# Two graph layers: tensor-product messages, then GIN messages, with scatter-add

A Trainium2 kernel in raw Bass, and a series of changes to it. Each change is traced through the code, then its result is given.

Edges are laid out as 392 tiles of 128, handled as 14 bodies of 14 tile pairs, once per layer. The gpsimd engine gathers source rows into `gather_ring` and adds summed messages to the node table by indirect DMA, while the sync engine loads indices into `src_ring` and stores gathered rows to `fetched`. The vector and scalar engines normalise rows and build masks and messages; the tensor engine spreads destinations, transposes, applies the mixing weights in layer 1, and sums messages with equal destination within a pair. Between the layers a dense pass over `x1` writes the base of `out`. Explicit semaphores, counted per pair, per half body or per DMA and separate for each layer, order all engines.

## The inputs

The reference program's inputs, by name, type and shape:

~~~text
x: float32 [100000, 32]
src: int32 [50000]
dst: int32 [50000]
edge_attr_3: float32 [50000, 3]
edge_attr_32: float32 [50000, 32]
edge_attr_5: float32 [50000, 5]
edge_weight1: float32 [50000, 1]
L0_gnn_W: float32 [6, 8, 8]
L1_gnn_eps: float32 [1]
~~~

## The kernel

This version passes the check below.

~~~python
import math
from contextlib import ExitStack
import numpy as np
import concourse.bass as bass
import concourse.mybir as mybir
P = 128
NODES, FEAT, EDGES = 100000, 32, 50000
MULT = 8
SPH = 9
EPS_LN = 1e-5
PAIRS_PER_CHUNK = 7
CHUNK = 2 * PAIRS_PER_CHUNK
CHUNKS_PER_BODY = 2
BODY = CHUNK * CHUNKS_PER_BODY
BODY_PAIRS = BODY // 2
BODIES = -(-EDGES // (P * BODY))
TILES = BODIES * BODY
PAIRS = TILES // 2
SPARE = NODES
PAD_DST = NODES + 2 * P
DENSE_ROWS = 56
DENSE_STEPS = 2 * -(-(PAD_DST + 1) // (2 * P * DENSE_ROWS))
ROWS_PER_PART = DENSE_STEPS * DENSE_ROWS
TABLE = P * ROWS_PER_PART
AHEAD = {1: 2, 2: 6}
COMBOS = [(0, 0, 0), (0, 1, 1), (1, 0, 1), (1, 1, 0), (1, 1, 1), (2, 1, 1)]
def clebsch_gordan():
    f = math.factorial
    def coefficient(j1, m1, j2, m2, j3, m3):
        if m3 != m1 + m2:
            return 0.0
        low = max(0, j2 - j3 - m1, j1 + m2 - j3)
        high = min(j1 + j2 - j3, j1 - m1, j2 + m2)
        pref = (2 * j3 + 1) * f(j3 + j1 - j2) * f(j3 - j1 + j2) * f(j1 + j2 - j3) / f(j1 + j2 + j3 + 1)
        pref *= f(j3 + m3) * f(j3 - m3) * f(j1 - m1) * f(j1 + m1) * f(j2 - m2) * f(j2 + m2)
        s = 0.0
        for v in range(low, high + 1):
            s += (-1) ** v / (f(v) * f(j1 + j2 - j3 - v) * f(j1 - m1 - v) * f(j2 + m2 - v)
                              * f(j3 - j2 + m1 + v) * f(j3 - j1 - m2 + v))
        return math.sqrt(pref) * s
    def su2(l1, l2, l3):
        c = np.zeros((2 * l1 + 1, 2 * l2 + 1, 2 * l3 + 1), dtype=np.complex128)
        for m1 in range(-l1, l1 + 1):
            for m2 in range(-l2, l2 + 1):
                if -l3 <= m1 + m2 <= l3:
                    c[m1 + l1, m2 + l2, m1 + m2 + l3] = coefficient(l1, m1, l2, m2, l3, m1 + m2)
        return c
    def real_basis(l):
        q = np.zeros((2 * l + 1, 2 * l + 1), dtype=np.complex128)
        for m in range(-l, 0):
            q[l + m, l + abs(m)] = 1 / np.sqrt(2)
            q[l + m, l - abs(m)] = -1j / np.sqrt(2)
        q[l, l] = 1.0
        for m in range(1, l + 1):
            q[l + m, l + abs(m)] = (-1) ** m / np.sqrt(2)
            q[l + m, l - abs(m)] = 1j * (-1) ** m / np.sqrt(2)
        return (-1j) ** l * q
    out = {}
    for l1, l2, l3 in COMBOS:
        c = np.einsum("ij,kl,mn,ikn->jlm", real_basis(l1), real_basis(l2),
                      np.conj(real_basis(l3)).T, su2(l1, l2, l3)).real
        out[l1, l2, l3] = (c / np.linalg.norm(c)).astype(np.float32)
    return out
def channel(f):
    return (0, f, 0) if f < MULT else (1, (f - MULT) // 3, (f - MULT) % 3)
def cg_table():
    cg = clebsch_gordan()
    sph = [(0, 0)] + [(1, i) for i in range(3)] + [(2, i) for i in range(5)]
    table = np.zeros((FEAT, FEAT, SPH), np.float32)
    for fi in range(FEAT):
        ln, _, j = channel(fi)
        for fo in range(FEAT):
            lo, _, k = channel(fo)
            for s, (le, i) in enumerate(sph):
                if (le, ln, lo) in cg:
                    table[fi, fo, s] = cg[le, ln, lo][i, j, k]
    return table.reshape(FEAT, FEAT * SPH)
W_BLOCKS = [(0, 3), (1, 1), (2, 4), (5, 5)]
def build(nc, x, src, dst, sh, edge_feat, cg, w_rows, eps, x1, out):
    fp32, i32 = mybir.dt.float32, mybir.dt.int32
    ALU, ACT, AX = mybir.AluOpType, mybir.ActivationFunctionType, mybir.AxisListType
    OUTS = FEAT * SPH
    ds = bass.ds
    with ExitStack() as ctx:
        def sb(name, shape, dt=fp32):
            return ctx.enter_context(nc.sbuf_tensor(name, shape, dt))
        def ps(name, shape):
            return ctx.enter_context(nc.psum_tensor(name, shape, fp32))
        def sem(name):
            return ctx.enter_context(nc.semaphore(name))
        sh_all = sb("sh_all", [P, TILES * SPH])
        edge_all = sb("edge_all", [P, TILES * FEAT])
        dst_int = sb("dst_int", [P, TILES], i32)
        dst_all = sb("dst_all", [P, TILES])
        off_spare = sb("off_spare", [P, TILES])
        row_all = sb("row_all", [P, TILES], i32)
        fetched = sb("fetched", [P, TILES * FEAT])
        ident = sb("ident", [P, P])
        earlier = sb("earlier", [P, 3 * P])
        spare_int = sb("spare_int", [P, 2], i32)
        spare = sb("spare", [P, 2])
        cg_sb = sb("cg_sb", [2 * FEAT, OUTS])
        w_sb = sb("w_sb", [2 * FEAT, len(W_BLOCKS) * MULT])
        mix = sb("mix", [2 * FEAT, OUTS])
        ln_eps = sb("ln_eps", [P, 1])
        gin_scale = sb("gin_scale", [P, 1])
        src_ring = sb("src_ring", [P, BODY], i32)
        gather_ring = sb("gather_ring", [P, BODY, FEAT])
        dst_ring = sb("dst_ring", [P, BODY])
        row_ring = sb("row_ring", [P, BODY], i32)
        sum_ring = sb("sum_ring", [P, BODY, FEAT])
        h_ring = sb("h_ring", [P, BODY, FEAT])
        hT = sb("hT", [2 * FEAT, 2, P])
        same = sb("same", [P, 2, 2, 2 * P])
        msg = sb("msg", [P, 2, 2, FEAT])
        prod = sb("prod", [P, 2, FEAT, SPH])
        junk = sb("junk", [P, 3 * P])
        earlier_n = sb("earlier_n", [P, 2])
        shift = sb("shift", [P, 2])
        ln_sum = sb("ln_sum", [P, CHUNK])
        centred = sb("centred", [P, CHUNK, FEAT])
        square = sb("square", [P, CHUNK, FEAT])
        ln_var = sb("ln_var", [P, CHUNK])
        ln_std = sb("ln_std", [P, CHUNK])
        ln_rstd = sb("ln_rstd", [P, CHUNK])
        normed = sb("normed", [P, CHUNK, FEAT])
        D = DENSE_ROWS
        dx = sb("dx", [P, 2, D, FEAT])
        d_out = sb("d_out", [P, 2, D, FEAT])
        d_cen = sb("d_cen", [P, D, FEAT])
        d_sq = sb("d_sq", [P, D, FEAT])
        d_h = sb("d_h", [P, D, FEAT])
        d_sum = sb("d_sum", [P, D])
        d_var = sb("d_var", [P, D])
        d_std = sb("d_std", [P, D])
        d_rstd = sb("d_rstd", [P, D])
        dstT = [ps(f"dstT{i}", [P, 512]) for i in range(2)]
        hT_ps = ps("hT_ps", [P, 512])
        y = [ps(f"y{i}", [P, 2, 512]) for i in range(2)]
        total = ps("total", [P, 512])
        edges_in = sem("edges_in")
        feat_in = sem("feat_in")
        x1_copied = sem("x1_copied")
        masks_ready = sem("masks_ready")
        consts_step = sem("consts_step")
        consts_ready = sem("consts_ready")
        dst_ready = sem("dst_ready")
        names = ["added", "dstT_ready", "hT_ready", "hT_copied", "y_ready", "y_used", "same_ready",
                 "earlier_ready", "shift_ready", "msg_ready", "total_ready", "total_copied",
                 "ring_dst_ready", "summed", "centred_ready", "square_ready", "var_ready", "std_ready",
                 "rstd_ready", "normed_ready", "chunk_ready", "unrelued", "src0", "src1",
                 "gathered0", "gathered1", "fetched0", "fetched1", "rows_ready", "gather_begun", "add_begun"]
        S = {layer: {n: sem(f"l{layer}_{n}") for n in names} for layer in (1, 2)}
        dn = {n: sem("dense_" + n) for n in ["in0", "in1", "summed", "centred", "square", "var", "std",
                                              "rstd", "h", "out", "stored0", "stored1"]}
        block = ctx.enter_context(nc.Block())
        def wait(eng, s, value):
            if isinstance(value, int) and value <= 0:
                return
            eng.wait_ge(s, value)
        def add_landed(i, pair):
            if isinstance(i, int) and i * BODY_PAIRS + pair < 0:
                return 0
            return i * BODY_PAIRS + pair + 2
        def bodies(eng, body):
            body(0)
            with eng.Fori(1, BODIES) as i:
                body(i)
        def cols(i, k, n, width=1):
            return ds(i * (BODY * width) + k * width, n * width)
        @block.sync
        def _(sp):
            def fetch(layer):
                s = S[layer]
                src_sem = [s["src0"], s["src1"]]
                fetched_sem = [s["fetched0"], s["fetched1"]]
                gathered = [s["gathered0"], s["gathered1"]]
                sp.dma_start(src_ring[:, 0:CHUNK], src[:, 0:CHUNK]).then_inc(src_sem[0], 16)
                with sp.Fori(0, BODIES) as i:
                    for h in range(2):
                        nxt = 1 - h
                        sp.wait_ge(s["gather_begun"], i * 2 + h + 1)
                        sp.dma_start(src_ring[:, nxt * CHUNK:(nxt + 1) * CHUNK],
                                     src[:, cols(i, (h + 1) * CHUNK, CHUNK)]).then_inc(src_sem[nxt], 16)
                        sp.wait_ge(gathered[h], i * (16 * CHUNK) + 16 * CHUNK)
                        sp.dma_start(fetched[:, cols(i, h * CHUNK, CHUNK, FEAT)],
                                     gather_ring[:, h * CHUNK:(h + 1) * CHUNK, :].rearrange("p t f -> p (t f)"))\
                            .then_inc(fetched_sem[h], 16)
                sp.wait_ge(src_sem[0], 16 * (BODIES + 1))
            sp.dma_start(dst_int[:, :], dst).then_inc(edges_in, 16)
            sp.dma_start(cg_sb[0:FEAT, :], cg).then_inc(edges_in, 16)
            sp.dma_start(cg_sb[FEAT:2 * FEAT, :], cg).then_inc(edges_in, 16)
            sp.dma_start(w_sb[:, :], w_rows).then_inc(edges_in, 16)
            sp.dma_start(gin_scale[:, :], eps.to_broadcast([P, 1])).then_inc(edges_in, 16)
            sp.dma_start(sh_all[:, :], sh).then_inc(edges_in, 16)
            sp.dma_start(x1.rearrange("(a b) f -> a (b f)", a=1024),
                         x.rearrange("(a b) f -> a (b f)", a=1024)).then_inc(x1_copied, 16)
            fetch(1)
            sp.dma_start(edge_all[:, :], edge_feat).then_inc(feat_in, 16)
            fetch(2)
        @block.gpsimd
        def _(pool):
            def gather(layer, table, i, h, k):
                s = S[layer]
                t = h * CHUNK + k
                if k == 0:
                    pool.wait_ge(s[f"src{h}"], i * 16 + 16)
                    pool.wait_ge(s[f"fetched{h}"], i * 16)
                    pool.sem_inc(s["gather_begun"], 1)
                pool.indirect_dma_start(gather_ring[:, t, :], None, table,
                                        bass.IndirectOffsetOnAxis(src_ring[:, t:t + 1], 0))\
                    .then_inc(s[f"gathered{h}"], 16)
            def add(layer, table, i, pair):
                s = S[layer]
                pool.wait_ge(s["total_copied"], i * BODY_PAIRS + pair + 1)
                pool.wait_ge(s["added"], i * (32 * BODY_PAIRS) + 32 * pair)
                pool.sem_inc(s["add_begun"], 1)
                for t in (2 * pair, 2 * pair + 1):
                    pool.indirect_dma_start(table, bass.IndirectOffsetOnAxis(row_ring[:, t:t + 1], 0),
                                            sum_ring[:, t, :], None, compute_op=ALU.add)\
                        .then_inc(s["added"], 16)
            def layer_dmas(layer, source, target, wait_for_target):
                ahead = AHEAD[layer]
                with pool.Fori(0, ahead) as i:
                    for t in range(BODY):
                        gather(layer, source, i, t // CHUNK, t % CHUNK)
                wait_for_target()
                with pool.Fori(ahead, BODIES) as i:
                    for pair in range(BODY_PAIRS):
                        for t in (2 * pair, 2 * pair + 1):
                            gather(layer, source, i, t // CHUNK, t % CHUNK)
                        add(layer, target, i - ahead, pair)
                with pool.Fori(BODIES - ahead, BODIES) as i:
                    for pair in range(BODY_PAIRS):
                        add(layer, target, i, pair)
                pool.wait_ge(S[layer]["added"], 32 * PAIRS)
            nc.gpsimd.memset(ident[:, :], 0.0).then_inc(masks_ready, 1)
            nc.gpsimd.memset(earlier[:, :], 1.0).then_inc(masks_ready, 1)
            nc.gpsimd.iota(spare_int[:, :], pattern=[[P, 2]], base=SPARE, channel_multiplier=1)\
                .then_inc(masks_ready, 1)
            pool.wait_ge(masks_ready, 3)
            nc.gpsimd.affine_select(out=ident[:, :], in_=ident[:, :], compare_op=ALU.not_equal, fill=1.0,
                                    base=0, pattern=[[-1, P]], channel_multiplier=1).then_inc(masks_ready, 1)
            for at in (0, 2 * P):
                nc.gpsimd.affine_select(out=earlier[:, at:at + P], in_=earlier[:, at:at + P],
                                        compare_op=ALU.is_gt, fill=0.0, base=0, pattern=[[-1, P]],
                                        channel_multiplier=1).then_inc(masks_ready, 1)
            layer_dmas(1, x, x1, lambda: pool.wait_ge(x1_copied, 16))
            pool.wait_ge(S[1]["fetched0"], 16 * BODIES)
            pool.wait_ge(S[1]["fetched1"], 16 * BODIES)
            def dense_stored():
                pool.wait_ge(dn["stored0"], 16 * (DENSE_STEPS // 2))
                pool.wait_ge(dn["stored1"], 16 * (DENSE_STEPS // 2))
            layer_dmas(2, x1, out, dense_stored)
        @block.scalar
        def _(act):
            def ring_dst(layer, i, h):
                s = S[layer]
                wait(act, s["dstT_ready"], i * BODY_PAIRS + (h - 1) * PAIRS_PER_CHUNK)
                nc.scalar.activation(dst_ring[:, h * CHUNK:(h + 1) * CHUNK],
                                     dst_all[:, cols(i, h * CHUNK, CHUNK)], ACT.Copy)\
                    .then_inc(s["ring_dst_ready"], 1)
            def norm_square(layer, i, h):
                s = S[layer]
                act.wait_ge(s["centred_ready"], i * 2 + h + 1)
                nc.scalar.activation(square[:, :, :], centred[:, :, :], ACT.Square).then_inc(s["square_ready"], 1)
            def norm_std(layer, i, h):
                s = S[layer]
                act.wait_ge(s["var_ready"], i * 2 + h + 1)
                nc.scalar.activation(ln_std[:, :], ln_var[:, :], ACT.Sqrt, bias=ln_eps[:, :],
                                     scale=1.0 / FEAT).then_inc(s["std_ready"], 1)
            def copy_total(layer, i, pair):
                s = S[layer]
                act.wait_ge(s["total_ready"], i * BODY_PAIRS + pair + 1)
                wait(act, s["add_begun"], add_landed(i, pair - BODY_PAIRS))
                nc.scalar.activation(sum_ring[:, 2 * pair:2 * pair + 2, :],
                                     total[:, 0:2 * FEAT].rearrange("p (a f) -> p a f", a=2),
                                     ACT.Copy).then_inc(s["total_copied"], 1)
            def copy_hT(i, pair):
                s = S[1]
                act.wait_ge(s["hT_ready"], i * BODY_PAIRS + pair + 1)
                wait(act, s["y_ready"], i * BODY_PAIRS + pair - 1)
                slot = pair % 2
                nc.scalar.activation(hT[:, slot, :], hT_ps[0:2 * FEAT, 0:P], ACT.Copy)\
                    .then_inc(s["hT_copied"], 1)
            act.wait_ge(consts_ready, 1)
            act.wait_ge(dst_ready, 1)
            def layer1(i):
                ring_dst(1, i, 0)
                norm_square(1, i, 0)
                norm_std(1, i, 0)
                for pair in range(BODY_PAIRS):
                    if pair == 3:
                        ring_dst(1, i, 1)
                        norm_square(1, i, 1)
                        norm_std(1, i, 1)
                    copy_hT(i, pair)
                    if pair:
                        copy_total(1, i, pair - 1)
                copy_total(1, i, BODY_PAIRS - 1)
            bodies(act, layer1)
            act.wait_ge(S[1]["added"], 32 * PAIRS)
            x1_rows = x1.rearrange("(p r) f -> p (r f)", p=P)
            out_rows = out.rearrange("(p r) f -> p (r f)", p=P)
            def dense_load(i, h):
                act.dma_start(dx[:, h, :, :].rearrange("p r f -> p (r f)"),
                              x1_rows[:, ds(i * (2 * D * FEAT) + h * D * FEAT, D * FEAT)])\
                    .then_inc(dn[f"in{h}"], 16)
            dense_load(0, 0)
            dense_load(0, 1)
            def dense(i, last=False):
                for h in range(2):
                    act.wait_ge(dn["centred"], i * 2 + h + 1)
                    nc.scalar.activation(d_sq[:, :, :], d_cen[:, :, :], ACT.Square).then_inc(dn["square"], 1)
                    act.wait_ge(dn["var"], i * 2 + h + 1)
                    nc.scalar.activation(d_std[:, :], d_var[:, :], ACT.Sqrt, bias=ln_eps[:, :],
                                         scale=1.0 / FEAT).then_inc(dn["std"], 1)
                    act.wait_ge(dn["out"], i * 2 + h + 1)
                    act.dma_start(out_rows[:, ds(i * (2 * D * FEAT) + h * D * FEAT, D * FEAT)],
                                  d_out[:, h, :, :].rearrange("p r f -> p (r f)")).then_inc(dn[f"stored{h}"], 16)
                    if not last:
                        dense_load(i + 1, h)
            with act.Fori(0, DENSE_STEPS // 2 - 1) as i:
                dense(i)
            dense(DENSE_STEPS // 2 - 1, last=True)
            act.wait_ge(S[1]["dstT_ready"], PAIRS)
            def relu_message(i, h):
                s = S[2]
                act.wait_ge(s["unrelued"], i * 2 + h + 1)
                wait(act, s["total_ready"], i * BODY_PAIRS + (h - 1) * PAIRS_PER_CHUNK)
                nc.scalar.activation(h_ring[:, h * CHUNK:(h + 1) * CHUNK, :], normed[:, :, :], ACT.Relu)\
                    .then_inc(s["chunk_ready"], 1)
            def layer2(i):
                for h in range(2):
                    ring_dst(2, i, h)
                    norm_square(2, i, h)
                    norm_std(2, i, h)
                    relu_message(i, h)
                    for pair in range(h * PAIRS_PER_CHUNK, (h + 1) * PAIRS_PER_CHUNK):
                        copy_total(2, i, pair)
            bodies(act, layer2)
        @block.vector
        def _(dve):
            bc = lambda ap, shape: ap.to_broadcast(shape)
            nc.vector.memset(ln_eps[:, :], EPS_LN).then_inc(consts_step, 1)
            dve.wait_ge(edges_in, 16 * 6)
            dve.wait_ge(masks_ready, 6)
            cg_v = cg_sb[:, :].rearrange("p (g s) -> p g s", s=SPH)
            mix_v = mix[:, :].rearrange("p (g s) -> p g s", s=SPH)
            w_v = w_sb[:, :].rearrange("p (b o) -> p b o", b=len(W_BLOCKS))
            nc.vector.tensor_tensor(mix_v[:, 0:MULT, :], cg_v[:, 0:MULT, :],
                                    w_v[:, 0, :].unsqueeze(2).to_broadcast([2 * FEAT, MULT, SPH]), ALU.mult)\
                .then_inc(consts_step, 1)
            for blk, s0, s1 in ((1, 0, 1), (2, 1, 4), (3, 4, 9)):
                for k in range(3):
                    nc.vector.tensor_tensor(
                        mix_v[:, MULT + k:FEAT:3, s0:s1], cg_v[:, MULT + k:FEAT:3, s0:s1],
                        w_v[:, blk, :].unsqueeze(2).to_broadcast([2 * FEAT, MULT, s1 - s0]), ALU.mult)\
                        .then_inc(consts_step, 1)
            nc.vector.tensor_copy(dst_all[:, :], dst_int[:, :]).then_inc(consts_step, 1)
            nc.vector.tensor_copy(spare[:, :], spare_int[:, :]).then_inc(consts_step, 1)
            nc.vector.tensor_scalar(gin_scale[:, :], gin_scale[:, :], 1.0, None, ALU.add).then_inc(consts_step, 1)
            dve.wait_ge(consts_step, 14)
            for b in range(2):
                last = nc.vector.tensor_scalar(off_spare[:, b:TILES:2], dst_all[:, b:TILES:2],
                                               spare[:, b:b + 1], None, ALU.subtract)
                last.then_inc(consts_step, 1)
            dve.wait_ge(consts_step, 16)
            dve.sem_inc(consts_ready, 1)
            dve.sem_inc(dst_ready, 1)
            def normalise(layer, i, h):
                s = S[layer]
                c1 = i * 2 + h + 1
                rows = fetched[:, cols(i, h * CHUNK, CHUNK, FEAT)].rearrange("p (t f) -> p t f", f=FEAT)
                wide = [P, CHUNK, FEAT]
                dve.wait_ge(s[f"fetched{h}"], i * 16 + 16)
                nc.vector.tensor_reduce(ln_sum[:, :], rows, axis=AX.X, op=ALU.add).then_inc(s["summed"], 1)
                dve.wait_ge(s["summed"], c1)
                nc.vector.scalar_tensor_tensor(out=centred[:, :, :], in0=ln_sum[:, :].unsqueeze(2).to_broadcast(wide),
                                               scalar=-1.0 / FEAT, in1=rows, op0=ALU.mult, op1=ALU.add)\
                    .then_inc(s["centred_ready"], 1)
                dve.wait_ge(s["square_ready"], c1)
                nc.vector.tensor_reduce(ln_var[:, :], square[:, :, :], axis=AX.X, op=ALU.add)\
                    .then_inc(s["var_ready"], 1)
                dve.wait_ge(s["std_ready"], c1)
                nc.vector.reciprocal(ln_rstd[:, :], ln_std[:, :]).then_inc(s["rstd_ready"], 1)
                dve.wait_ge(s["rstd_ready"], c1)
                if layer == 1:
                    wait(dve, s["hT_ready"], i * BODY_PAIRS + (h - 1) * PAIRS_PER_CHUNK)
                    to, done = h_ring[:, h * CHUNK:(h + 1) * CHUNK, :], s["chunk_ready"]
                else:
                    if not (isinstance(i, int) and i == 0 and h == 0):
                        dve.wait_ge(s["chunk_ready"], c1 - 1)
                    to, done = normed[:, :, :], s["normed_ready"]
                nc.vector.scalar_tensor_tensor(out=to, in0=centred[:, :, :], scalar=0.0,
                                               in1=ln_rstd[:, :].unsqueeze(2).to_broadcast(wide),
                                               op0=ALU.max, op1=ALU.mult).then_inc(done, 1)
                if layer == 2:
                    feats = edge_all[:, cols(i, h * CHUNK, CHUNK, FEAT)].rearrange("p (t f) -> p t f", f=FEAT)
                    dve.wait_ge(s["normed_ready"], c1)
                    nc.vector.tensor_tensor(normed[:, :, :], normed[:, :, :], feats, ALU.add)\
                        .then_inc(s["unrelued"], 1)
            def compare(layer, i, pair):
                s = S[layer]
                slot = pair % 2
                dve.wait_ge(s["dstT_ready"], i * BODY_PAIRS + pair + 1)
                wait(dve, s["total_ready"], i * BODY_PAIRS + pair - 1)
                for b in range(2):
                    last = nc.vector.tensor_scalar(same[:, slot, b, :], dstT[slot][:, 0:2 * P],
                                                   dst_all[:, cols(i, 2 * pair + b, 1)], None, ALU.is_equal)
                last.then_inc(s["same_ready"], 1)
            def count_earlier(i, pair):
                s = S[1]
                slot = pair % 2
                for b in range(2):
                    n = (b + 1) * P
                    last = nc.vector.scalar_tensor_tensor(
                        out=junk[:, b * P:b * P + n], in0=dstT[slot][:, 0:n], scalar=dst_all[:, cols(i, 2 * pair + b, 1)],
                        in1=earlier[:, b * P:b * P + n], op0=ALU.is_equal, op1=ALU.mult,
                        accum_out=earlier_n[:, b:b + 1])
                    last.then_inc(s["earlier_ready"], 1)
            def layer1(i):
                normalise(1, i, 0)
                s = S[1]
                for pair in range(BODY_PAIRS):
                    if pair == 3:
                        normalise(1, i, 1)
                    slot = pair % 2
                    q1 = i * BODY_PAIRS + pair + 1
                    t2 = cols(i, 2 * pair, 2)
                    dve.wait_ge(s["dstT_ready"], q1)
                    count_earlier(i, pair)
                    compare(1, i, pair)
                    dve.wait_ge(s["earlier_ready"], i * (2 * BODY_PAIRS) + 2 * pair + 2)
                    nc.vector.scalar_tensor_tensor(out=shift[:, :], in0=earlier_n[:, :], scalar=0.0,
                                                   in1=off_spare[:, t2], op0=ALU.is_gt, op1=ALU.mult)\
                        .then_inc(s["shift_ready"], 1)
                    dve.wait_ge(s["y_ready"], q1)
                    sph = sh_all[:, cols(i, 2 * pair, 2, SPH)].rearrange("p (t o s) -> p t o s", t=2, o=1)
                    nc.vector.tensor_tensor(prod[:, :, :, :],
                                            y[slot][:, :, 0:OUTS].rearrange("p t (g s) -> p t g s", s=SPH),
                                            sph.to_broadcast([P, 2, FEAT, SPH]), ALU.mult)\
                        .then_inc(s["y_used"], 1)
                    dve.wait_ge(s["shift_ready"], q1)
                    nc.vector.tensor_tensor(row_all[:, t2], dst_all[:, t2], shift[:, :], ALU.subtract)
                    wait(dve, s["add_begun"], add_landed(i, pair - BODY_PAIRS))
                    nc.vector.tensor_tensor(row_ring[:, 2 * pair:2 * pair + 2], dst_all[:, t2], shift[:, :],
                                            ALU.subtract).then_inc(s["rows_ready"], 1)
                    dve.wait_ge(s["y_used"], q1)
                    nc.vector.tensor_reduce(msg[:, slot, :, :], prod[:, :, :, :], axis=AX.X, op=ALU.add)\
                        .then_inc(s["msg_ready"], 1)
            bodies(dve, layer1)
            wide = [P, D, FEAT]
            def dense(i):
                for h in range(2):
                    k1 = i * 2 + h + 1
                    dve.wait_ge(dn[f"in{h}"], i * 16 + 16)
                    nc.vector.tensor_reduce(d_sum[:, :], dx[:, h, :, :], axis=AX.X, op=ALU.add)\
                        .then_inc(dn["summed"], 1)
                    dve.wait_ge(dn["summed"], k1)
                    nc.vector.scalar_tensor_tensor(out=d_cen[:, :, :], in0=d_sum[:, :].unsqueeze(2).to_broadcast(wide),
                                                   scalar=-1.0 / FEAT, in1=dx[:, h, :, :],
                                                   op0=ALU.mult, op1=ALU.add).then_inc(dn["centred"], 1)
                    dve.wait_ge(dn["square"], k1)
                    nc.vector.tensor_reduce(d_var[:, :], d_sq[:, :, :], axis=AX.X, op=ALU.add)\
                        .then_inc(dn["var"], 1)
                    dve.wait_ge(dn["std"], k1)
                    nc.vector.reciprocal(d_rstd[:, :], d_std[:, :]).then_inc(dn["rstd"], 1)
                    dve.wait_ge(dn["rstd"], k1)
                    nc.vector.scalar_tensor_tensor(out=d_h[:, :, :], in0=d_cen[:, :, :], scalar=0.0,
                                                   in1=d_rstd[:, :].unsqueeze(2).to_broadcast(wide),
                                                   op0=ALU.max, op1=ALU.mult).then_inc(dn["h"], 1)
                    dve.wait_ge(dn["h"], k1)
                    wait(dve, dn[f"stored{h}"], i * 16)
                    nc.vector.scalar_tensor_tensor(out=d_out[:, h, :, :], in0=d_h[:, :, :],
                                                   scalar=gin_scale[:, :], in1=dx[:, h, :, :],
                                                   op0=ALU.mult, op1=ALU.add).then_inc(dn["out"], 1)
            with dve.Fori(0, DENSE_STEPS // 2) as i:
                dense(i)
            dve.wait_ge(feat_in, 16)
            dve.wait_ge(S[1]["total_ready"], PAIRS)
            dve.wait_ge(S[1]["added"], 32 * PAIRS)
            def ring_rows(i, h):
                wait(dve, S[2]["add_begun"], add_landed(i, (h - 1) * PAIRS_PER_CHUNK - 1))
                nc.vector.tensor_copy(row_ring[:, h * CHUNK:(h + 1) * CHUNK], row_all[:, cols(i, h * CHUNK, CHUNK)])\
                    .then_inc(S[2]["rows_ready"], 1)
            def layer2(i):
                for h in range(2):
                    normalise(2, i, h)
                    ring_rows(i, h)
                    for pair in range(h * PAIRS_PER_CHUNK, (h + 1) * PAIRS_PER_CHUNK):
                        compare(2, i, pair)
            bodies(dve, layer2)
        @block.tensor
        def _(pe):
            def spread_dst(layer, i, pair):
                s = S[layer]
                slot = pair % 2
                if pair % PAIRS_PER_CHUNK == 0:
                    pe.wait_ge(s["ring_dst_ready"], i * 2 + pair // PAIRS_PER_CHUNK + 1)
                wait(pe, s["same_ready"], i * BODY_PAIRS + pair - 1)
                for b in range(2):
                    t = 2 * pair + b
                    last = nc.tensor.matmul(dstT[slot][:, b * P:(b + 1) * P],
                                            dst_ring[:, t:t + 1].to_broadcast([P, P]), ident[:, :],
                                            start=True, stop=True)
                last.then_inc(s["dstT_ready"], 1)
            def expand(i, pair):
                s = S[1]
                slot = pair % 2
                nc.tensor.transpose(hT_ps[0:2 * FEAT, 0:P],
                                    h_ring[:, 2 * pair:2 * pair + 2, :].rearrange("p t f -> p (t f)"),
                                    ident[:, :]).then_inc(s["hT_ready"], 1)
                pe.wait_ge(s["hT_copied"], i * BODY_PAIRS + pair + 1)
                wait(pe, s["y_used"], i * BODY_PAIRS + pair - 1)
                for b in range(2):
                    rows = slice(b * FEAT, (b + 1) * FEAT)
                    last = nc.tensor.matmul(y[slot][:, b, 0:OUTS], hT[rows, slot, :], mix[rows, :],
                                            start=True, stop=True)
                last.then_inc(s["y_ready"], 1)
            def combine(layer, i, pair):
                s = S[layer]
                slot = pair % 2
                pe.wait_ge(s["same_ready"], i * BODY_PAIRS + pair + 1)
                if layer == 1:
                    pe.wait_ge(s["msg_ready"], i * BODY_PAIRS + pair + 1)
                wait(pe, s["total_copied"], i * BODY_PAIRS + pair)
                for a in range(2):
                    to = total[:, a * FEAT:(a + 1) * FEAT]
                    for b in range(2):
                        m = msg[:, slot, b, :] if layer == 1 else h_ring[:, 2 * pair + b, :]
                        last = nc.tensor.matmul(to, same[:, slot, b, a * P:(a + 1) * P], m,
                                                start=(b == 0), stop=(b == 1))
                last.then_inc(s["total_ready"], 1)
            pe.wait_ge(consts_ready, 1)
            def layer1(i):
                for pair in range(BODY_PAIRS):
                    if pair % PAIRS_PER_CHUNK == 0:
                        pe.wait_ge(S[1]["chunk_ready"], i * 2 + pair // PAIRS_PER_CHUNK + 1)
                    wait(pe, S[1]["hT_copied"], i * BODY_PAIRS + pair)
                    spread_dst(1, i, pair)
                    expand(i, pair)
                    if pair:
                        combine(1, i, pair - 1)
                combine(1, i, BODY_PAIRS - 1)
            bodies(pe, layer1)
            pe.wait_ge(S[1]["total_copied"], PAIRS)
            pe.wait_ge(S[1]["same_ready"], PAIRS)
            def layer2(i):
                for h in range(2):
                    for pair in range(h * PAIRS_PER_CHUNK, (h + 1) * PAIRS_PER_CHUNK):
                        spread_dst(2, i, pair)
                        if pair % PAIRS_PER_CHUNK == 0:
                            pe.wait_ge(S[2]["chunk_ready"], i * 2 + h + 1)
                        else:
                            combine(2, i, pair - 1)
                    combine(2, i, (h + 1) * PAIRS_PER_CHUNK - 1)
            bodies(pe, layer2)
def kernel(x, src, dst, edge_attr_3, edge_attr_32, edge_attr_5, edge_weight1, L0_gnn_W, L1_gnn_eps):
    import concourse.bacc as bacc
    from concourse.bass_utils import run_bass_kernel_spmd
    def padded(a, rows, fill=0):
        a = np.asarray(a)
        out = np.full((rows,) + a.shape[1:], fill, a.dtype)
        out[:len(a)] = a
        return out
    slots = P * TILES
    src_cols = np.zeros((P, TILES + CHUNK), np.int32)
    src_cols[:, :TILES] = padded(src, slots).reshape(P, TILES)
    sh = np.concatenate([np.asarray(edge_weight1), np.asarray(edge_attr_3), np.asarray(edge_attr_5)], axis=1)
    w = np.asarray(L0_gnn_W)
    w_rows = np.stack([np.stack([w[W_BLOCKS[b][channel(f)[0]], channel(f)[1]] for b in range(len(W_BLOCKS))])
                       for f in range(FEAT)]).reshape(FEAT, -1)
    arrays = {
        "x": padded(x, TABLE),
        "src": src_cols,
        "dst": padded(dst, slots, PAD_DST).reshape(P, TILES),
        "sh": padded(sh, slots).reshape(P, TILES * SPH),
        "edge_feat": padded(edge_attr_32, slots).reshape(P, TILES * FEAT),
        "cg": cg_table(),
        "w_rows": np.concatenate([w_rows, w_rows]),
        "eps": np.asarray(L1_gnn_eps).reshape(1, 1),
    }
    nc = bacc.Bacc("TRN2", target_bir_lowering=False, num_devices=1)
    feeds, args = {}, []
    for name, a in arrays.items():
        feeds[f"in_{name}"] = np.ascontiguousarray(a)
        args.append(nc.dram_tensor(f"in_{name}", a.shape, mybir.dt.from_np(a.dtype), kind="ExternalInput").ap())
    x1 = nc.dram_tensor("x1", (TABLE, FEAT), mybir.dt.float32, kind="Internal").ap()
    out = nc.dram_tensor("out", (TABLE, FEAT), mybir.dt.float32, kind="ExternalOutput").ap()
    build(nc, *args, x1, out)
    result = run_bass_kernel_spmd(nc, [feeds], core_ids=[0])
    return result.results[0]["out"][:NODES]
~~~

## The check

Each version is built for the chip and then run in the instruction-level simulator with its race detector on. The run must end, and the outputs must be finite and agree with the reference within bounds. A version can fail by a data race (a PSUM bank conflict among them), a semaphore race, a deadlock, NaN or inf, wrong values, a read of memory that it has not written, or a refusal by the build. The simulator fills memory that was never written with NaN and refuses most reads of bytes that still belong to an earlier tile.

## Change 1, to the kernel above

~~~diff
--- before.py
+++ after.py
@@ -273,15 +273,16 @@
                 s = S[layer]
                 act.wait_ge(s["total_ready"], i * BODY_PAIRS + pair + 1)
                 wait(act, s["add_begun"], add_landed(i, pair - BODY_PAIRS))
+                slot = 64 * (pair % 2)
                 nc.scalar.activation(sum_ring[:, 2 * pair:2 * pair + 2, :],
-                                     total[:, 0:2 * FEAT].rearrange("p (a f) -> p a f", a=2),
+                                     total[:, slot:slot + 2 * FEAT].rearrange("p (a f) -> p a f", a=2),
                                      ACT.Copy).then_inc(s["total_copied"], 1)
             def copy_hT(i, pair):
                 s = S[1]
                 act.wait_ge(s["hT_ready"], i * BODY_PAIRS + pair + 1)
                 wait(act, s["y_ready"], i * BODY_PAIRS + pair - 1)
                 slot = pair % 2
-                nc.scalar.activation(hT[:, slot, :], hT_ps[0:2 * FEAT, 0:P], ACT.Copy)\
+                nc.scalar.activation(hT[:, slot, :], hT_ps[0:2 * FEAT, slot * P:(slot + 1) * P], ACT.Copy)\
                     .then_inc(s["hT_copied"], 1)
             act.wait_ge(consts_ready, 1)
             act.wait_ge(dst_ready, 1)
@@ -508,7 +509,7 @@
             def expand(i, pair):
                 s = S[1]
                 slot = pair % 2
-                nc.tensor.transpose(hT_ps[0:2 * FEAT, 0:P],
+                nc.tensor.transpose(hT_ps[0:2 * FEAT, slot * P:(slot + 1) * P],
                                     h_ring[:, 2 * pair:2 * pair + 2, :].rearrange("p t f -> p (t f)"),
                                     ident[:, :]).then_inc(s["hT_ready"], 1)
                 pe.wait_ge(s["hT_copied"], i * BODY_PAIRS + pair + 1)
~~~

The change makes `copy_total` read `total` at a column offset that alternates with the pair, and makes the transpose in `expand` and the read in `copy_hT` alternate between two halves of `hT_ps`. Two things are to be checked: whether the columns of `total` read for each pair are those `combine` wrote for it, and whether `copy_hT` reads the half of `hT_ps` that `expand` wrote for the same pair.

`combine` writes `total[:, a * FEAT:(a + 1) * FEAT]` for `a` 0 and 1. With `FEAT` 32 these are columns 0 to 63 for every pair; its own `slot = pair % 2` indexes only `same` and `msg`. No other line writes `total`. `copy_total` now sets `slot = 64 * (pair % 2)`, so it reads columns 0 to 63 for an even pair and 64 to 127 for an odd one.

In `expand` and `copy_hT` both slices are `hT_ps[0:2 * FEAT, slot * P:(slot + 1) * P]` with the same `pair % 2`, and the read waits for `hT_ready` of its own pair. Columns 0 to 255 lie inside the 512 allocated, so this place holds.

The fault is in `total`. In the first body the scalar engine copies pair 0 from written columns. For pair 1 its wait for `total_ready` of 2 is met by matmuls that wrote columns 0 to 63, and the activation then reads columns 64 to 127, where nothing was ever stored. On a chip, stale PSUM contents would be added to `x1` in place of pair 1's sums.

Verdict: it reads memory that it has not written, or goes out of bounds.

Result: the version read memory that it had not written, or went out of bounds.

~~~text
RuntimeError: Attempt to read data for psum tensor total (id: 6) accessed memory that's uninitialized
~~~

## Change 2, to the kernel above

This one passes the check and is taken as given; a later change starts from it.

~~~diff
--- before.py
+++ after.py
@@ -205,7 +205,7 @@
                 t = h * CHUNK + k
                 if k == 0:
                     pool.wait_ge(s[f"src{h}"], i * 16 + 16)
-                    pool.wait_ge(s[f"fetched{h}"], i * 16)
+                    wait(pool, s[f"fetched{h}"], i * 16)
                     pool.sem_inc(s["gather_begun"], 1)
                 pool.indirect_dma_start(gather_ring[:, t, :], None, table,
                                         bass.IndirectOffsetOnAxis(src_ring[:, t:t + 1], 0))\
@@ -213,7 +213,7 @@
             def add(layer, table, i, pair):
                 s = S[layer]
                 pool.wait_ge(s["total_copied"], i * BODY_PAIRS + pair + 1)
-                pool.wait_ge(s["added"], i * (32 * BODY_PAIRS) + 32 * pair)
+                wait(pool, s["added"], i * (32 * BODY_PAIRS) + 32 * pair)
                 pool.sem_inc(s["add_begun"], 1)
                 for t in (2 * pair, 2 * pair + 1):
                     pool.indirect_dma_start(table, bass.IndirectOffsetOnAxis(row_ring[:, t:t + 1], 0),
~~~

## Change 3, to the kernel above

~~~diff
--- before.py
+++ after.py
@@ -443,7 +443,7 @@
                         .then_inc(s["y_used"], 1)
                     dve.wait_ge(s["shift_ready"], q1)
                     nc.vector.tensor_tensor(row_all[:, t2], dst_all[:, t2], shift[:, :], ALU.subtract)
-                    wait(dve, s["add_begun"], add_landed(i, pair - BODY_PAIRS))
+                    wait(dve, s["added"], i * (32 * BODY_PAIRS) + 32 * (pair + 1 - BODY_PAIRS))
                     nc.vector.tensor_tensor(row_ring[:, 2 * pair:2 * pair + 2], dst_all[:, t2], shift[:, :],
                                             ALU.subtract).then_inc(s["rows_ready"], 1)
                     dve.wait_ge(s["y_used"], q1)
@@ -481,7 +481,7 @@
             dve.wait_ge(S[1]["total_ready"], PAIRS)
             dve.wait_ge(S[1]["added"], 32 * PAIRS)
             def ring_rows(i, h):
-                wait(dve, S[2]["add_begun"], add_landed(i, (h - 1) * PAIRS_PER_CHUNK - 1))
+                wait(dve, S[2]["added"], i * (32 * BODY_PAIRS) + 32 * (h - 1) * PAIRS_PER_CHUNK)
                 nc.vector.tensor_copy(row_ring[:, h * CHUNK:(h + 1) * CHUNK], row_all[:, cols(i, h * CHUNK, CHUNK)])\
                     .then_inc(S[2]["rows_ready"], 1)
             def layer2(i):
~~~

The change makes the vector engine wait on `added`, in place of `add_begun`, before it rewrites `row_ring` in both layers. Two things are to be checked: whether each new threshold is reached only after the additions that read those `row_ring` columns have landed, and whether the vector engine's waits on `added` are free of a semaphore race with the increments of additions in flight.

Each pair issues two additions with `.then_inc(s["added"], 16)`, 32 per pair. Write q for `14 * i + pair`. Layer 1 rewrites columns last read by pair q - 14 and awaits 32 * (q - 13), the total of pairs 0 to q - 14. `ring_rows` rewrites a half last read by pair 14i + 7(h - 1) - 1 and awaits 32 * (14i + 7(h - 1)), the total through that pair. In body 0 every value is at or below zero and is omitted: layer 1 has no earlier reader, and `dve.wait_ge(S[1]["added"], 32 * PAIRS)` precedes layer 2.

The Trainium skill's page "DMA: Bandwidth & Descriptors" warns that DMAs in flight on one semaphore can fill each other's count. Here Pool waits for `added` to reach 32n before issuing pair n, so only one pair's two additions are in flight. All thresholds are multiples of 32, so no later increment can stand in for an earlier one, and each layer has its own `added`.

Each replaced wait needed the pair after that last reader begun (q - 13 in layer 1), a later point, so the new waits close no circle.

Verdict: it passes the check.

Result: the version passed the check.

## Change 4, on top of change 2

~~~diff
--- before.py
+++ after.py
@@ -162,9 +162,9 @@
             if isinstance(i, int) and i * BODY_PAIRS + pair < 0:
                 return 0
             return i * BODY_PAIRS + pair + 2
-        def bodies(eng, body):
+        def bodies(eng, body, n=BODIES):
             body(0)
-            with eng.Fori(1, BODIES) as i:
+            with eng.Fori(1, n) as i:
                 body(i)
         def cols(i, k, n, width=1):
             return ds(i * (BODY * width) + k * width, n * width)
@@ -221,15 +221,17 @@
                         .then_inc(s["added"], 16)
             def layer_dmas(layer, source, target, wait_for_target):
                 ahead = AHEAD[layer]
-                with pool.Fori(0, ahead) as i:
+                def gather_body(i):
                     for t in range(BODY):
                         gather(layer, source, i, t // CHUNK, t % CHUNK)
-                wait_for_target()
-                with pool.Fori(ahead, BODIES) as i:
+                def add_body(i):
                     for pair in range(BODY_PAIRS):
                         for t in (2 * pair, 2 * pair + 1):
-                            gather(layer, source, i, t // CHUNK, t % CHUNK)
-                        add(layer, target, i - ahead, pair)
+                            gather(layer, source, i + ahead, t // CHUNK, t % CHUNK)
+                        add(layer, target, i, pair)
+                bodies(pool, gather_body, ahead)
+                wait_for_target()
+                bodies(pool, add_body, BODIES - ahead)
                 with pool.Fori(BODIES - ahead, BODIES) as i:
                     for pair in range(BODY_PAIRS):
                         add(layer, target, i, pair)
@@ -475,8 +477,7 @@
                     nc.vector.scalar_tensor_tensor(out=d_out[:, h, :, :], in0=d_h[:, :, :],
                                                    scalar=gin_scale[:, :], in1=dx[:, h, :, :],
                                                    op0=ALU.mult, op1=ALU.add).then_inc(dn["out"], 1)
-            with dve.Fori(0, DENSE_STEPS // 2) as i:
-                dense(i)
+            bodies(dve, dense, DENSE_STEPS // 2)
             dve.wait_ge(feat_in, 16)
             dve.wait_ge(S[1]["total_ready"], PAIRS)
             dve.wait_ge(S[1]["added"], 32 * PAIRS)
~~~

The change peels the first pass of the gather, gather-and-add and vector `dense` loops through `bodies`, and indexes the additions by `i` and the gathers by `i + ahead`. Two things are to be checked: whether the loops gather and add every body exactly once in the order other engines expect, and whether each wait on `fetched0`/`fetched1`, `added` or `stored0`/`stored1` omitted in a peeled pass protects nothing.

`gather_body` covers body 0, then `Fori(1, ahead)`, so bodies 0 to `ahead - 1`. `add_body` runs `i` from 0 to `BODIES - ahead - 1`, gathering body `i + ahead` and adding body `i`; the untouched last loop adds the rest. With `BODIES` 14, layer 1 (`ahead` 2) gathers 0-1 then 2-13 and adds 0-11 then 12-13; layer 2 (`ahead` 6) gathers 0-5 then 6-13 and adds 0-7 then 8-13. Tile order within a body is the one in the version it starts from, `wait_for_target()` still precedes the first addition, and `dense` still makes 7 passes.

A peeled pass has `i` as the integer 0, so `wait` omits only values of 0, which any semaphore already meets. For `fetched0`/`fetched1` that is body 0 of a layer; before layer 2, Pool waits for both layer 1 counts at `16 * BODIES`. The gathers in `add_body(0)` carry 32 or 96 and keep their waits. For `added` only pair 0 loses its wait, with no earlier pair. For `stored0`/`stored1` it is the first write of each `d_out` half, before any store.

Verdict: it passes the check.

Result: the version passed the check.

## Change 5, to the kernel above

~~~diff
--- before.py
+++ after.py
@@ -537,7 +537,7 @@
                 for pair in range(BODY_PAIRS):
                     if pair % PAIRS_PER_CHUNK == 0:
                         pe.wait_ge(S[1]["chunk_ready"], i * 2 + pair // PAIRS_PER_CHUNK + 1)
-                    wait(pe, S[1]["hT_copied"], i * BODY_PAIRS + pair)
+                    wait(pe, S[1]["hT_copied"], i * BODY_PAIRS + pair - 1)
                     spread_dst(1, i, pair)
                     expand(i, pair)
                     if pair:
~~~

The change lowers by one the `hT_copied` count that the tensor engine's `layer1` awaits before `spread_dst` and `expand`. Two things are to be checked: whether each transpose into `hT_ps` is still ordered after `copy_hT` has read the previous pair, and whether that order also holds at the first pair of a body, where the previous pair belongs to the body before.

`expand` issues the transpose of its pair and then `pe.wait_ge(s["hT_copied"], i * BODY_PAIRS + pair + 1)` before its two matmuls into `y`. Write q for `14 * i + pair`. Before those matmuls of pair q - 1 the tensor engine has awaited a count of q, and `copy_hT` gives one increment per pair, after its read of `hT_ps`. The transpose of pair q comes later in the same program. The Trainium skill's page "TensorE: Matmul & The Clock Gate" states that MATMULs start and complete in program order and that a transpose is a MATMUL. So pair q's transpose follows the read of pair q - 1, whatever the altered wait asks; it now asks for q - 1, a count already reached.

At the first pair of body `i`, the last `expand` of the body before has pair 13 and awaits 14 * (i - 1) + 14, which is 14i. That covers all 14i earlier pairs, and the `combine` calls, waits and `spread_dst` that stand between do not touch `hT_ps`. In body 0, pair 0 has no predecessor; pair 1, whose altered wait is omitted, is held by the count of 1 awaited inside pair 0's `expand`.

Verdict: it passes the check.

Result: the version passed the check.

## Change 6, to the kernel above

~~~diff
--- before.py
+++ after.py
@@ -179,7 +179,6 @@
                 with sp.Fori(0, BODIES) as i:
                     for h in range(2):
                         nxt = 1 - h
-                        sp.wait_ge(s["gather_begun"], i * 2 + h + 1)
                         sp.dma_start(src_ring[:, nxt * CHUNK:(nxt + 1) * CHUNK],
                                      src[:, cols(i, (h + 1) * CHUNK, CHUNK)]).then_inc(src_sem[nxt], 16)
                         sp.wait_ge(gathered[h], i * (16 * CHUNK) + 16 * CHUNK)
~~~

The change removes the sync engine's wait on `gather_begun` before it loads the next half of `src_ring`. Two things are to be checked: whether the remaining waits on `gathered0`/`gathered1` keep each load behind the gathers that read that half of `src_ring`, and whether `src0`/`src1` cannot be incremented again before `gather` has passed its wait for the earlier load, across the layer boundary included.

Number the half bodies c = 2i + h. In step c the sync engine loads chunk c + 1 into the half that held chunk c - 1. Step c - 1 passed `sp.wait_ge(gathered[h], i * (16 * CHUNK) + 16 * CHUNK)`: 14 gathers of 16, 224 per body. Gathers of chunk c + 1 cannot supply that count early, because `gather` first awaits `fetched` of chunk c - 1, whose store follows this wait. All gathers that read the half are therefore complete before it is overwritten.

Those gathers were issued after `pool.wait_ge(s[f"src{h}"], i * 16 + 16)`, so Pool had passed its wait for chunk c - 1 before the next increment of that semaphore could be issued. The last load, chunk 28, raises layer 1's `src0` to 240 after the gathers of chunk 26, whose wait was 224, are done; `sp.wait_ge(src_sem[0], 16 * (BODIES + 1))` then sees it landed.

Layer 2 counts on its own `src0`/`src1`. Its first two loads overwrite halves whose last layer 1 readers, chunks 26 and 27, were awaited in steps 26 and 27.

Verdict: it passes the check.

Result: the version passed the check.
